# A change to a kernel

A Trainium2 kernel in Tile. Each change is traced through the code before it is run; then its result is given, and at the end why.

## The inputs

From the reference program:

~~~python
kernel_name = 'mk_seq_preln_d1_jaxref_r4_85541d'
_drawn_inputs = setup_inputs
def setup_inputs(seed: int=0):
    np.random.seed(seed)
    _w = jnp.asarray
    def _L0_attn_setup():
        import jax, jax.numpy as jnp
        import numpy as np
        B, T, D, H = (64, 128, 256, 256)
        key = jax.random.key(seed)
        k1, k2, k3 = jax.random.split(key, 3)
        scale = 0.02
        return {'x': jax.random.normal(k1, (B, T, D), dtype=jnp.float32), 'Wi': jax.random.normal(k2, (H, D), dtype=jnp.float32) * scale, 'bi': jnp.zeros((H,), dtype=jnp.float32), 'Wh': jax.random.normal(k3, (H, H), dtype=jnp.float32) * scale, 'bh': jnp.zeros((H,), dtype=jnp.float32)}
    _L0_attn_in = _L0_attn_setup()
    def _L0_ffn_setup():
        import jax, jax.numpy as jnp
        import numpy as np
        B, T, D = (4, 512, 256)
        H, DH, E, SEL = (8, 64, 5, 2)
        def _topk_mask(logits, k):
            _, idx = jax.lax.top_k(logits, k)
            return jnp.sum(jax.nn.one_hot(idx, logits.shape[-1], dtype=logits.dtype), axis=-2)
        key = jax.random.key(seed)
        ks = jax.random.split(key, 7)
        s = 0.02
        x = jax.random.normal(ks[0], (B, T, D), dtype=jnp.float32)
        Wq = jax.random.normal(ks[1], (D, H * DH), dtype=jnp.float32) * s
        Wk = jax.random.normal(ks[2], (D, H * DH), dtype=jnp.float32) * s
        Ws = jax.random.normal(ks[3], (D, H * E), dtype=jnp.float32) * s
        Wd = jax.random.normal(ks[4], (D, H * E), dtype=jnp.float32) * s
        Wv = jax.random.normal(ks[5], (E, D, DH), dtype=jnp.float32) * s
        Wo = jax.random.normal(ks[6], (E, DH, D), dtype=jnp.float32) * s
        return {'x': x, 'Wq': Wq, 'Wk': Wk, 'Ws': Ws, 'Wd': Wd, 'Wv': Wv, 'Wo': Wo}
    _L0_ffn_in = _L0_ffn_setup()
    _d = {'L0_attn_x': _L0_attn_in['x'], 'L0_attn_Wi': _L0_attn_in['Wi'], 'L0_attn_bi': _L0_attn_in['bi'], 'L0_attn_Wh': _L0_attn_in['Wh'], 'L0_attn_bh': _L0_attn_in['bh'], 'L0_ffn_Wq': _L0_ffn_in['Wq'], 'L0_ffn_Wk': _L0_ffn_in['Wk'], 'L0_ffn_Ws': _L0_ffn_in['Ws'], 'L0_ffn_Wd': _L0_ffn_in['Wd'], 'L0_ffn_Wv': _L0_ffn_in['Wv'], 'L0_ffn_Wo': _L0_ffn_in['Wo']}
    _x0 = _d['L0_attn_x']
    _d['L0_attn_x'] = jax.random.normal(jax.random.fold_in(jax.random.key(seed), 1), (2, 2048, 256), dtype=_x0.dtype)
    del _x0
    return _d
def setup_inputs(seed=0):
    import zlib
    import numpy as np
    out = dict(_drawn_inputs(seed))
    spreads = {'L0_attn_bi': (0.0, 0.1), 'L0_attn_bh': (0.0, 0.1)}
    factors = {'L0_ffn_Wq': 8.0,
     'L0_ffn_Wk': 8.0,
     'L0_ffn_Ws': 7.448,
     'L0_ffn_Wd': 5.795,
     'L0_ffn_Wv': 2.752,
     'L0_ffn_Wo': 2.773}
    for name, (base, spread) in spreads.items():
        noise = np.random.default_rng([zlib.crc32(name.encode()), seed]).standard_normal(out[name].shape)
        drawn = base * np.exp(spread * noise) if base else spread * noise
        out[name] = jnp.asarray(drawn.astype(out[name].dtype))
    for name, factor in factors.items():
        out[name] = (out[name] * factor).astype(out[name].dtype)
    return out
~~~

## The kernel

This version passes the check below. Parts that the changes do not touch are left out, as marked.

~~~python
from contextlib import ExitStack
import concourse.bass as bass
import concourse.tile as tile
from concourse import mybir
from concourse.masks import make_identity
from concourse._compat import with_exitstack
F32 = mybir.dt.float32
I32 = mybir.dt.int32
BF16 = mybir.dt.bfloat16
AF = mybir.ActivationFunctionType
ALU = mybir.AluOpType
AX = mybir.AxisListType
P = 128
EPS = 1e-5
PSUM = bass.MemoryType.PSUM
@with_exitstack
def rnn_then_switchhead_kernel(
    ctx: ExitStack,
    tc: tile.TileContext,
    x: bass.AP,
    WiT: bass.AP,
    bi: bass.AP,
# ... lines 23 to 31 left out
):
    nc = tc.nc
    B, T, D = x.shape
    E, _, DH = Wv.shape
    H = Wq.shape[1] // DH
    KC = D // P
    NCH = T // P
    NP = H // 2
    QB = 512
    NQ = T // QB
    QS = QB // P
    ED = E * DH
    HE = H * E
    SCALE = float(DH) ** -0.5
    const = ctx.enter_context(tc.tile_pool(name="const", bufs=1))
    keep = ctx.enter_context(tc.tile_pool(name="keep", bufs=1))
    ep = ctx.enter_context(tc.tile_pool(name="early", bufs=2))
    rw = ctx.enter_context(ExitStack())
    rconst = rw.enter_context(tc.tile_pool(name="rconst", bufs=1))
    xt = []
    for c in range(NCH):
        t = rconst.tile([P, B, D], F32, tag=f"x{c}", name=f"x{c}")
        xt.append(t)
    dram = ctx.enter_context(tc.tile_pool(name="dram", bufs=1, space=bass.MemoryType.DRAM))
    x1d = dram.tile([NCH, P, B, D], F32, name="x1d")
    yd = dram.tile([B, T // 512, P, E, 256], F32, name="yd")
    dT = dram.tile([B, H, T // 512, 2, E, 2, P], BF16, name="dT")
    rd = dram.tile([B * H * (T // 512), P, 4], F32, name="rd")
    xvd = dram.tile([B, NCH // 4, P, 4, DH, E], F32, name="xvd")
    def load_x(c):
        nc.sync.dma_start(
            out=xt[c], in_=x.rearrange("b (n s) d -> s n b d", s=NCH)[c]
        )
    load_x(0)
    wi = rconst.tile([P, KC, D], F32, name="wi")
    wh = rconst.tile([P, KC, D], F32, name="wh")
    bias = rconst.tile([P, 2, KC], F32, name="bias")
    bsum = rconst.tile([P, KC], F32, name="bsum")
# ... lines 70 to 74 left out
    ident = const.tile([P, P], F32, name="ident")
# ... lines 76 to 78 left out
    wvg = const.tile([P, KC, ED + 2 * HE], F32, name="wvg")
# ... lines 80 to 82 left out
    wq = const.tile([P, KC, H * DH], F32, name="wq")
    wk = const.tile([P, KC, H * DH], F32, name="wk")
    wo = const.tile([P, E, D], F32, name="wo")
# ... lines 86 to 94 left out
    ones64 = const.tile([P, DH], F32, name="ones64")
    nc.vector.memset(ones64, 1.0)
    unit = const.tile([P, 1], F32, name="unit")
    nc.vector.memset(unit, 1.0)
    den_low = const.tile([P, B * H * NQ], F32, name="den_low")
    xT_of = [keep.tile([P, KC, T], F32, name=f"xT{b}") for b in range(B)]
    gates_of = [keep.tile([P, NCH, HE], F32, name=f"gates{b}") for b in range(B)]
    masks_of = [keep.tile([P, NCH, HE], F32, name=f"masks{b}") for b in range(B)]
    gl_of = {}
    def new_logits(b, k):
        gl_of[b, k] = keep.tile([P, NCH // 2, 2 * HE], F32, tag=f"gl{k}", name=f"gl{b}_{k}")
    def stats(dst, src):
        nc.vector.bn_stats(dst[0], src)
        nc.vector.bn_aggr(dst[1], dst[0])
    def roots(pool, var, n, nm):
        got = {}
        def begin():
            v = pool.tile([P, n], F32, tag="rt_v", name=f"v{nm}")
            nc.vector.tensor_scalar(v, var, EPS, None, ALU.add)
            half = pool.tile([P, n], I32, tag="rt_i", name=f"i{nm}")
            nc.vector.tensor_scalar(half, v.bitcast(I32), 1, None, ALU.logical_shift_right)
            y = pool.tile([P, n], I32, tag="rt_y", name=f"y{nm}")
            nc.vector.tensor_scalar(y, half, -1.0, float(0x5F3759DF), ALU.mult, ALU.add)
            got["v"], got["y"] = v, y.bitcast(F32)
        def better(k):
            v, y = got["v"], got["y"]
            a = pool.tile([P, n], F32, tag="rt_a", name=f"a{nm}_{k}")
            nc.vector.scalar_tensor_tensor(a, y, -0.5, y, ALU.mult, ALU.mult)
            h = pool.tile([P, n], F32, tag="rt_h", name=f"h{nm}_{k}")
            nc.vector.tensor_tensor(h, a, v, ALU.mult)
            z = pool.tile([P, n], F32, tag="rt_z" if k < 3 else "rt_r", name=f"z{nm}_{k}")
            nc.vector.scalar_tensor_tensor(z, h, 1.5, y, ALU.add, ALU.mult)
            got["y"] = z
        return got, [begin] + [lambda k=k: better(k) for k in range(4)]
    def offset(dst, mean, root):
        nc.vector.scalar_tensor_tensor(dst, mean, -1.0, root, ALU.mult, ALU.mult)
    S = NCH
    NS = P
    rst = rw.enter_context(tc.tile_pool(name="rst", bufs=1))
    xi = rst.tile([P, KC, S, B, NS], F32, name="xi")
    hs = rst.tile([P, KC, S, B, NS], F32, name="hs")
    ends = rst.tile([P, KC, B, NS + 1], F32, name="ends")
    ones = rst.tile([P, 1], F32, name="ones")
    nc.vector.memset(ends, 0.0)
    nc.vector.memset(ones, 1.0)
    HN = NCH // 2
    base = const.tile([P, E], F32, name="base")
    for e in range(E):
        nc.gpsimd.memset(base[:, e : e + 1], float(E - 1 - e))
    def choose(pool, scratch, b, c0, nm):
        G = 8 * 2 * H
        got = {}
        gt = gates_of[b][:, c0 : c0 + 8, :]
        def begin():
            got[0] = pool.tile([P, G, E], F32, tag="rank", bufs=1, name=f"rank{nm}")
            gv = gt
            nc.vector.tensor_scalar(gv, gl_of[b, c0 // HN][:, :, 0:HE], -87.0, None, ALU.max)
            nc.scalar.activation(gv, gv, AF.Exp, scale=-1.0)
            nc.scalar.copy(got[0], base.unsqueeze(1).to_broadcast([P, G, E]))
        def pair(d):
            if d == 1:
                begin()
            rank = got[0]
            g = gl_of[b, c0 // HN].rearrange("p c (g e) -> p (c g) e", e=E)
            w = E - d
            above = scratch([P, G, w], f"ge{nm}_{d}")
            nc.vector.tensor_tensor(above, g[:, :, 0:w], g[:, :, d:], ALU.is_ge)
            nc.vector.tensor_tensor(rank[:, :, d:], rank[:, :, d:], above, ALU.add)
            nc.vector.tensor_tensor(rank[:, :, 0:w], rank[:, :, 0:w], above, ALU.subtract)
        def settle():
            rank = got[0].rearrange("p (c g) e -> p c (g e)", c=8)
            gv = gt
            nc.vector.tensor_scalar(gv, gv, 1.0, None, ALU.add)
            nc.vector.reciprocal(gv, gv)
            nc.vector.scalar_tensor_tensor(gv, rank[:, :, 0:HE], 1.5, gv, ALU.is_lt, ALU.mult)
            nc.vector.tensor_scalar(
                masks_of[b][:, c0 : c0 + 8, :], rank[:, :, HE:], 1.5, None, ALU.is_lt
            )
        return [lambda d=d: pair(d) for d in range(1, E)] + [settle]
    TOL = 4 * 2.0**-23
    S0 = 2
    apart = const.tile([P, 1], F32, name="apart")
    IN = [(0, 2), (2, 2), (4, 4), (8, 4), (12, 4)]
    OUT = [(0, 8), (8, 4), (12, 4)]
    LATE = 12
    late_of = {}
    with tc.tile_pool(name="prep", bufs=2) as pp, tc.tile_pool(
        name="lna", bufs=2
    ) as lnp, tc.tile_pool(name="step", bufs=2) as sp, tc.tile_pool(
        name="ps_f", bufs=2, space=PSUM
    ) as ps_f, tc.tile_pool(name="ps_h", bufs=1, space=PSUM) as ps_h, tc.manual_schedule():
# ... lines 186 to 188 left out
        def measure(c):
            g = group_in[c]
            c0, n = IN[g]
            if c == c0:
                norm_of[g] = [lnp.tile([P, 4, B, 2], F32, tag="mv", name=f"mva{g}")]
            mv = norm_of[g][0]
            for b in range(B):
                st = lnp.tile([P, 6], F32, tag="st", name=f"sta{c}_{b}")
# ... lines 197 to 203 left out
            nb = lnp.tile([P, n * B], F32, tag="nb", name=f"nba{g}")
            offset(nb, mvf[:, :, 0], got["y"])
            norm_of[g] += [got["y"], nb]
        def norm_in(c):
            g = group_in[c]
            _, r, nb = norm_of[g]
            xn = pp.tile([P, B, D], F32, tag="xn", bufs=3, name=f"xn{c}")
            for b in range(B):
                k = (c - IN[g][0]) * B + b
                if b == 0:
                    nc.scalar.activation(
                        xn[:, b, :],
                        xt[c][:, b, :],
                        AF.Identity,
                        scale=r[:, k : k + 1],
                        bias=nb[:, k : k + 1],
                    )
# ... lines 221 to 230 left out
        def turn_in(c):
            xn = made.pop(c)
            tp = ps_f.tile([P, KC, B, P], F32, tag="tp", name=f"tpa{c}")
            for kc in range(KC):
                for b in range(B):
                    nc.tensor.transpose(
                        tp[:, kc, b, :], xn[:, b, kc * P : (kc + 1) * P], ident
                    )
            xnT = pp.tile([P, KC, B, P], F32, tag="xnT", name=f"xnT{c}")
            nc.vector.tensor_copy(xnT, tp)
            made["T", c] = xnT
        def project_in(c):
            xnT = made.pop(("T", c))
            for mc in range(KC):
                px = ps_f.tile([P, B, P], F32, tag="px", name=f"px{c}_{mc}")
# ... lines 246 to 256 left out
        def advance(nm, s, b, prev, h):
            pre = xi[:, :, s, b, :]
            if prev is not None:
                ph = ps_h.tile([P, KC, NS], F32, tag=f"ph{b}", name=f"ph{nm}_{s}_{b}")
# ... lines 261 to 269 left out
                pre = sp.tile([P, KC, NS], F32, tag=f"pre{b}", name=f"pre{nm}_{s}_{b}")
                nc.vector.tensor_tensor(pre, ph, xi[:, :, s, b, :], ALU.add)
            nc.scalar.activation(h, pre, AF.Tanh)
        def step_a(s):
            for b in range(B):
                if s == S - 1:
                    h = ends[:, :, b, 1:]
                else:
                    h = sp.tile([P, KC, NS], F32, tag=f"h{b}", name=f"ha{s}_{b}")
                advance("a", s, b, h_of.get(b), h)
                h_of[b] = h
        def step_b(s):
            for b in range(B):
                prev = ends[:, :, b, 0:NS] if s == 0 else hs[:, :, s - 1, b, :]
                advance("b", s, b, prev, hs[:, :, s, b, :])
# ... lines 285 to 298 left out
        mv2 = lnp.tile([P, NCH, 2], F32, tag="mv2", bufs=1, name="mv2")
        root_of = {}
        def residual(c):
            tp = ps_f.tile([P, B, KC, P], F32, tag="tp", name=f"tpb{c}")
# ... lines 303 to 309 left out
            st = lnp.tile([P, 6], F32, tag="st2", name=f"stb{c}")
# ... lines 311 to 319 left out
            nb = lnp.tile([P, n], F32, tag="nb2", name=f"nbb{g}")
            offset(nb, m[:, :, 0], got["y"])
            root_of[g] = (got["y"], nb)
        def norm(c):
            g = group_out[c]
            r, nb = root_of[g]
            k = c - OUT[g][0]
            if c < LATE:
                if c % 2 == 0:
                    made["n", c // 2] = pp.tile([P, B, D], F32, tag="xn", bufs=3, name=f"xn2_{c}")
                xn = made["n", c // 2][:, c % 2, :]
            else:
                if c % 2 == 0:
                    late_of[c // 2] = ep.tile([P, 2, D], F32, tag="xl", name=f"xl{c}")
                xn = late_of[c // 2][:, c % 2, :]
            if c % 2:
                nc.scalar.activation(
                    xn, xt[c][:, 0, :], AF.Identity, scale=r[:, k : k + 1], bias=nb[:, k : k + 1]
                )
            else:
                eng = nc.gpsimd if c != LATE else nc.vector
                eng.tensor_scalar(
                    xn, xt[c][:, 0, :], r[:, k : k + 1], nb[:, k : k + 1], ALU.mult, ALU.add
                )
        def turn(c):
            xn = made["n", c // 2][:, c % 2, :]
            tp = ps_f.tile([P, KC, P], F32, tag="px", name=f"tpc{c}")
            for kc in range(KC):
                nc.tensor.transpose(tp[:, kc, :], xn[:, kc * P : (kc + 1) * P], ident)
            nc.scalar.copy(xT_of[0][:, :, c * P : (c + 1) * P], tp)
        def compare():
            N = KC * B * NS
            off = pp.tile([P, KC, B, NS], F32, tag="xn", bufs=3, name="off")
            nc.vector.tensor_tensor(off, hs[:, :, S - 1], ends[:, :, :, 1:], ALU.subtract)
            good = pp.tile([P, KC, B, NS], F32, tag="xn", bufs=3, name="good")
            nc.vector.tensor_scalar(good, off, TOL, None, ALU.is_le)
            nc.vector.scalar_tensor_tensor(good, off, -TOL, good, ALU.is_ge, ALU.mult)
            count = sp.tile([P, 1], F32, tag="count", bufs=1, name="count")
            nc.vector.tensor_reduce(
                count, good.rearrange("p c b n -> p (c b n)"), AX.X, ALU.add
            )
            nc.vector.tensor_scalar(apart, count, float(N) - 0.5, None, ALU.is_lt)
        jobs = {}
        for c in range(NCH):
            k = 9 + c // 2 if c < 8 else max(OUT[group_out[c]][0] + OUT[group_out[c]][1] + 1, 9 + c // 2)
            k += (c % 2) if c >= 12 else 0
            jobs.setdefault(k, []).append((norm, c))
            if c < LATE:
                jobs.setdefault(k + 1, []).append((turn, c))
        for k in range(max(jobs) + 1):
            if k < S:
                step_b(k)
            if 1 <= k <= S:
                residual(k - 1)
            for f, c in jobs.get(k, []):
                f(c)
        compare()
    rw.close()
    RUN = 4
    U_T = NCH // 2 // RUN
    LAG = U_T
    RING = RUN * (LAG + 1) + 2
    TINY = 2.0**-60
    att = ctx.enter_context(ExitStack())
    ap = att.enter_context(tc.tile_pool(name="attn", bufs=2))
    ps_s = att.enter_context(tc.tile_pool(name="ps_s", bufs=3, space=PSUM))
    ps_o = att.enter_context(tc.tile_pool(name="ps_o", bufs=1, space=PSUM))
    ps_m = att.enter_context(tc.tile_pool(name="ps_m", bufs=1, space=PSUM))
    ob = ps_o.tile([P, 2, QB // 2], F32, name="ob")
    def misc(shape, nm):
        return ps_m.tile(shape, F32, tag="m", name=nm)
    def wide(nm):
        return ps_s.tile([P, 2, QB], F32, tag="s", name=nm)
    heads = [(b, h) for b in range(B) for h in range(H)]
    units = [(i, n) for i in range(len(heads)) for n in range(NQ)]
    NU = len(units)
    HC = NCH // 2
    NT = NU * HC
    k_of, v_of, q_of, xq_of, y_of = {}, {}, {}, {}, {}
    ring, part_of, low_of, o_of, es_of, pd_of = {}, {}, {}, {}, {}, {}
    R = 32
    QH = QB // 2
    def keys(i, part):
        b, h = heads[i]
        if part == 0:
            k_of[i] = ep.tile([P, HC, P], F32, tag="k", name=f"k{i}")
        pk = wide(f"pk{i}_{part}")[:, 0].rearrange("p (c n) -> p c n", n=P)
        c0 = part * HC
        xc = xT_of[b].rearrange("p k (c o n) -> p k c o n", o=2, n=P)
        for kc in range(KC):
            for g in range(4):
                o, d0 = g // 2, h * DH + g % 2 * R
                nc.tensor.matmul(
                    pk[g * R : (g + 1) * R],
                    lhsT=wk[:, kc, d0 : d0 + R],
                    rhs=xc[:, kc, c0 // 2 : (c0 + HC) // 2, o, :],
                    start=kc == 0,
                    stop=kc == KC - 1,
                    tile_position=(0, g * R),
                )
        nc.scalar.copy(k_of[i][:, c0 // 2 : (c0 + HC) // 2, :], pk)
    def queries(i, part):
        b, h = heads[i]
        pq = wide(f"pq{i}_{part}")[:, 0]
        for kc in range(KC):
            for g in range(4):
                n, d0 = 2 * part + g // 2, h * DH + g % 2 * R
                nc.tensor.matmul(
                    pq[g * R : (g + 1) * R, :],
                    lhsT=wq[:, kc, d0 : d0 + R],
                    rhs=xT_of[b][:, kc, n * QB : (n + 1) * QB],
                    start=kc == 0,
                    stop=kc == KC - 1,
                    tile_position=(0, g * R),
                )
        q = ep.tile([P, QB], F32, tag="q", name=f"q{i}_{part}")
        qs = ep.tile([P, QB], F32, tag="qs", name=f"qs{i}_{part}")
        nc.scalar.mul(q, pq, -SCALE)
        nc.sync.dma_start(out=qs[0:DH, :], in_=q[DH:P, :])
        nc.sync.dma_start(out=qs[DH:P, :], in_=q[0:DH, :])
        q_of[i, 2 * part] = (q, qs)
        q_of[i, 2 * part + 1] = (qs, q)
    def experts(b, j):
        if j % 2 == 0:
            xq_of["x", b] = ap.tile([P, 4, DH, E], F32, tag="xw", name=f"xw{b}_{j}")
        xw = xq_of["x", b]
        pv = wide(f"pv{b}_{j}")
        for o in range(2):
            c = 2 * j + o
            for kc in range(KC):
                nc.tensor.matmul(
                    pv[:, o, 0 : ED + 2 * HE],
                    lhsT=xT_of[b][:, kc, c * P : (c + 1) * P],
                    rhs=wvg[:, kc, :],
                    start=kc == 0,
                    stop=kc == KC - 1,
# ... lines 456 to 468 left out
    def fetch(i, part):
        xq = ap.tile([P, 4, DH, E], F32, tag="xq", bufs=1, name=f"xq{i}_{part}")
        nc.sync.dma_start(out=xq, in_=xvd[heads[i][0], part])
        xq_of[i, part] = xq
    def gate(i, part):
        b, h = heads[i]
        pw = misc([P, 4, E], f"pw{i}_{part}")
        nc.scalar.copy(pw, gates_of[b][:, 4 * part : 4 * part + 4, h * E : (h + 1) * E])
        xq_of["w", i, part] = pw
    def mix(i, part):
        b, h = heads[i]
        if part == 0:
            v_of[i] = ap.tile([P, NCH, DH], F32, tag="v", name=f"v{i}")
        w = gates_of[b][:, 4 * part : 4 * part + 4, h * E : (h + 1) * E]
        tag = "xq" if i == 0 and part % 2 else "pr"
        pr = ap.tile([P, 4, DH, E], F32, tag=tag, bufs=1, name=f"pr{i}_{part}")
        xq = xq_of.pop((i, part))
        if i == 0:
            nc.gpsimd.tensor_tensor(pr, xq, w.unsqueeze(2).to_broadcast([P, 4, DH, E]), ALU.mult)
        else:
            pw = xq_of.pop(("w", i, part))
            nc.vector.tensor_tensor(pr, xq, pw.unsqueeze(2).to_broadcast([P, 4, DH, E]), ALU.mult)
        xq_of["p", i, part] = pr
    def mix_sum(i, part):
        pr = xq_of.pop(("p", i, part))
        nc.vector.tensor_reduce(v_of[i][:, 4 * part : 4 * part + 4, :], pr, AX.X, ALU.add)
    def scores(t):
        i, n = units[t // HC]
        c = t % HC
        ss = wide(f"s{t}")
        for g in range(4):
            for o in range(2):
                half = slice(o * DH, (o + 1) * DH)
                nc.tensor.matmul(
                    ss[g * R : (g + 1) * R, o, :],
                    lhsT=k_of[i][half, c, g * R : (g + 1) * R],
                    rhs=q_of[i, n][o][half, :],
                    start=True,
                    stop=True,
                    tile_position=(o * DH, g * R),
                )
        return ss
    def stage(t, ss):
        u, c = t // HC, t % HC
        if c == 0:
            part_of[u] = ap.tile([P, HC], F32, tag="part", name=f"part{u}")
        p = ap.tile([P, 2, QB], F32, tag="p", bufs=RING, name=f"p{t}")
        nc.vector.tensor_scalar(
            p, ss, 1.0, None, ALU.mult, ALU.min, accum_out=part_of[u][:, c : c + 1]
        )
        ring[t] = p
        if c == HC - 1:
            one = ap.tile([P, 1], F32, tag="one", name=f"one{u}")
            nc.vector.tensor_reduce(one, part_of.pop(u), AX.X, ALU.min)
            part_of["one", u] = one
    def find_low(u):
        pl = misc([P, P], f"pl{u}")
        nc.tensor.transpose(pl, part_of.pop(("one", u)).to_broadcast([P, P]), ident)
        low_of[u] = ap.tile([P, 1], F32, tag="low", name=f"low{u}")
        nc.vector.tensor_reduce(low_of[u], pl, AX.X, ALU.min)
    def exponential(t):
        nc.scalar.activation(ring[t], ring[t], AF.Exp, scale=-1.0, bias=low_of[t // HC])
    def add_up(t):
        u, c = t // HC, t % HC
        half = c // 4
        if c % 4 == 1:
            e = ap.tile([P, 2, QB], F32, tag=f"es{half}", bufs=2 - half, name=f"es{u}_{half}")
            nc.gpsimd.tensor_tensor(e, ring[t], ring[t - 1], ALU.add)
            es_of[u, half] = e
        elif c % 4 == 2:
            e = es_of[u, half]
            nc.gpsimd.tensor_tensor(e, e, ring[t], ALU.add)
        elif c % 4 == 3:
            nc.gpsimd.dma_start(out=es_of[u, half], in_=ring[t], accum_op=ALU.add)
    def join(u):
        e = es_of[u] = es_of.pop((u, 0))
        nc.gpsimd.tensor_tensor(e, e, es_of.pop((u, 1)), ALU.add)
        nc.gpsimd.tensor_tensor(e[:, 0], e[:, 0], e[:, 1], ALU.add)
    def products(t):
        u, c = t // HC, t % HC
        i, _ = units[u]
        if c == 0:
            o_of[u] = ob[:, 0]
        for o in range(2):
            for g in range(2):
                nc.tensor.matmul(
                    o_of[u][g * DH : (g + 1) * DH, :],
                    lhsT=v_of[i][:, 2 * c + o, :],
                    rhs=ring[t][:, o, g * QH : (g + 1) * QH],
                    start=c == 0 and o == 0,
                    stop=c == HC - 1 and o == 1,
                )
        ring.pop(t)
    def take(u):
        os = ap.tile([P, QH], F32, tag="os", name=f"os{u}")
        nc.scalar.copy(os, o_of.pop(u))
        o_of["s", u] = os
    def add_den(pd, src, begin, end):
        n = src.shape[1]
        for o in range(n):
            for g in range(2):
                nc.tensor.matmul(
                    pd[g * DH : (g + 1) * DH, :],
                    lhsT=ones64,
                    rhs=src[:, o, g * QH : (g + 1) * QH],
                    start=begin and o == 0,
                    stop=end and o == n - 1,
                    tile_position=(0, g * DH),
                )
    def den_place(u):
        if u not in pd_of:
            pc = misc([P, QB], f"pc{u}")
            pd_of[u] = (pc[:, 0:QH], pc[:, QH:])
        return pd_of[u][0]
    def denominator(u):
        pc = wide(f"pc{u}")[:, 0, 0 : 2 * P]
        eq = es_of.pop(u)[:, 0].rearrange("p (g r s) -> p g s r", g=4, r=R)
        for g in range(4):
            nc.tensor.matmul(
                pc[g * R : (g + 1) * R, 0:P],
                lhsT=ones64[:, 0:R],
                rhs=eq[:, g],
                start=True,
                stop=True,
                tile_position=(0, g * R),
            )
        pd_of[u] = pc
    def mask_turn(b, k):
        pm = misc([P, QB], f"pm{b}_{k}")[0 : 2 * HE].rearrange("q (j n) -> q j n", n=P)
        for j in range(4):
            c = k * HN + 2 * j
            nc.tensor.transpose(
                pm[:, j, :], masks_of[b][:, c : c + 2, :].rearrange("p c g -> p (c g)"), ident
            )
        mb = ap.tile([2 * HE, 4, P], BF16, tag="xn2", bufs=1, name=f"mb{b}_{k}")
        nc.scalar.copy(mb, pm)
        for j in range(4):
            for o in range(2):
                nc.sync.dma_start(
                    out=dT[b, :, 2 * k + j // 2, j % 2, :, o, :],
                    in_=mb[o * HE : (o + 1) * HE, j, :],
                )
    def mask_fetch(u):
        i, n = units[u]
        b, h = heads[i]
        tag = "pr" if u == NU - 1 else "mT"
        mT = ap.tile([P, E, QH], BF16, tag=tag, bufs=1, name=f"mT{u}")
        for g in range(2):
            row = dT[b, h, n, g].rearrange("e s p -> e (s p)")
            nc.sync.dma_start(
                out=mT[g * DH : (g + 1) * DH],
                in_=row.unsqueeze(0).to_broadcast([DH, E, QH]),
            )
        o_of["m", u] = mT
    def weigh(u):
        pc = pd_of.pop(u)
        pd, pt = pc[:, 0:P], pc[:, P:]
        pr = pt.rearrange("p (s r) -> p s r", r=R)[:, :, 0]
        nc.vector.transpose(pt, pd)
        nc.vector.tensor_scalar(
            pr, pr, TINY, None, ALU.max, ALU.min, accum_out=den_low[:, u : u + 1]
        )
        rc = ap.tile([P, 4], F32, tag="rc", name=f"rc{u}")
        nc.vector.reciprocal(rc, pr)
        nc.sync.dma_start(out=rd[u], in_=rc)
        rb = ap.tile([P, QH], F32, tag="rb", bufs=1, name=f"rb{u}")
        row = rd[u].rearrange("p s -> (p s)")
        for g in range(2):
            nc.sync.dma_start(
                out=rb[g * DH : (g + 1) * DH],
                in_=row[g * QH : (g + 1) * QH].unsqueeze(0).to_broadcast([DH, QH]),
            )
        o_of["r", u] = rb
    def scale(u):
        pb = ob[:, 1]
        nc.scalar.copy(pb, o_of.pop(("r", u)))
        pd_of[u] = (None, pb)
    def divide(u):
        pb = pd_of[u][1]
        nc.vector.tensor_tensor(pb, o_of.pop(("s", u)), pb, ALU.mult)
    def weigh_last(u):
        pd, po = pd_of[u]
        nc.vector.tensor_scalar(
            pd, pd, TINY, None, ALU.max, ALU.min, accum_out=den_low[:, u : u + 1]
        )
        nc.vector.reciprocal(pd, pd)
        nc.vector.tensor_tensor(po, o_of.pop(("s", u)), pd, ALU.mult)
    def masked(u, s0, s1):
        po = pd_of[u][1]
        w = slice(s0 * P, s1 * P)
        if s0 == 0:
            o_of["p", u] = ap.tile([P, E, QH], F32, tag="pro", name=f"pro{u}")
        nc.vector.tensor_tensor(
            o_of["p", u][:, :, w],
            po[:, w].unsqueeze(1).to_broadcast([P, E, (s1 - s0) * P]),
            o_of["m", u][:, :, w],
            ALU.mult,
        )
        if s1 == 2:
            pd_of.pop(u)
    def gather(u):
        i, n = units[u]
        b, h = heads[i]
        my = o_of.pop(("p", u))
        if h == 0:
            nc.sync.dma_start(out=yd[b, n], in_=my)
        else:
            nc.gpsimd.dma_start(out=yd[b, n], in_=my, accum_op=ALU.add)
    def recall(u):
        b, n = heads[units[u][0]][0], units[u][1]
        if u == NU - 1:
            y_of[b, n] = ap.tile([P, E, QH], F32, tag="xq", bufs=1, name=f"y{b}_{n}")
        else:
            y_of[b, n] = ap.tile([P, E, QH], F32, tag="xw", name=f"y{b}_{n}")
        nc.sync.dma_start(out=y_of[b, n], in_=yd[b, n])
    def join_last(u):
        b, n = heads[units[u][0]][0], units[u][1]
        y = y_of[b, n]
        nc.vector.tensor_tensor(y, y, o_of.pop(("p", u)), ALU.add)
    mv2 = ap.tile([P, NCH, 2], F32, tag="mv2", bufs=1, name="mv2b")
    later_of = {}
    def x_fetch(j, nm):
        xs = ep.tile([P, 2, D], F32, tag="xl", name=f"xs{nm}{j}")
        nc.sync.dma_start(
            out=xs, in_=x1d[2 * j : 2 * j + 2, :, 1, :].rearrange("c p d -> p c d")
        )
        later_of[nm, j] = xs
    def x_stats(c):
        st = ap.tile([P, 6], F32, tag="st2", name=f"st2_{c}")
        stats((st, mv2[:, c, :]), later_of["m", c // 2][:, c % 2, :])
    root_got, root_ops = roots(ap, mv2[:, :, 1], NCH, "c")
    def x_offset():
        nb = ap.tile([P, NCH], F32, tag="nb2", bufs=1, name="nb2b")
        offset(nb, mv2[:, :, 0], root_got["y"])
        root_got["nb"] = nb
    def x_norm(j):
        xs = later_of.pop(("n", j))
        xn = ap.tile([P, 2, D], F32, tag="xn2", bufs=1, name=f"xn2b_{j}")
        for o in range(2):
            c = 2 * j + o
            nc.scalar.activation(
                xn[:, o, :],
                xs[:, o, :],
                AF.Identity,
                scale=root_got["y"][:, c : c + 1],
                bias=root_got["nb"][:, c : c + 1],
            )
        later_of["x", j] = xn
    def x_turn(b, j):
        xn = later_of.pop(("x", j)) if b else late_of[j]
        tp = wide(f"tpd{b}_{j}")[:, :, 0 : KC * P].rearrange("p o (k n) -> p o k n", n=P)
        for o in range(2):
            for kc in range(KC):
                nc.tensor.transpose(tp[:, o, kc, :], xn[:, o, kc * P : (kc + 1) * P], ident)
        nc.scalar.copy(
            xT_of[b][:, :, 2 * j * P : (2 * j + 2) * P].rearrange("p k (o n) -> p o k n", n=P), tp
        )
    z_of = {}
    def rows_out(x, b, n, j):
        c0 = n * QS + j
        return x[c0 : c0 + QS // 2 + 1 : QS // 2].rearrange("c p d -> p c d")
    def fetch_out(b, n, j):
        z = ap.tile([P, 2, D], F32, tag="z", name=f"z{b}_{n}_{j}")
        nc.sync.dma_start(out=z, in_=rows_out(x1d[:, :, b, :], b, n, j))
        z_of[b, n, j] = z
    def project(pz, y, j, begin, end):
        for e in range(E):
            for g in range(2):
                half = slice(g * DH, (g + 1) * DH)
                nc.tensor.matmul(
                    pz[:, g, 0:D],
                    lhsT=y[half, e, j * P : (j + 1) * P],
                    rhs=wo[half, e, :],
                    start=begin and e == 0,
                    stop=end and e == E - 1,
                    tile_position=(g * DH, 0),
                )
    def finish_out(pz, b, n, j):
        z = z_of.pop((b, n, j))
        nc.vector.tensor_tensor(z, pz[:, :, 0:D], z, ALU.add)
        nc.sync.dma_start(
            out=rows_out(out[b].rearrange("(n s) d -> s n d", s=NCH), b, n, j), in_=z
        )
    def project_out(b, n, j):
        pz = wide(f"pz{b}_{n}_{j}")
        project(pz, y_of[b, n], j, True, True)
        finish_out(pz, b, n, j)
    head, mid, one, two, vec = {}, {}, {}, {}, {}
    def at(table, W, f, *a):
        table.setdefault(W, []).append(lambda: f(*a))
    H_W = NQ * U_T
    for k in range(2):
        if k:
            for part in range(2):
                at(vec, k, mix_sum, 0, part)
        for f in choose(ap, misc, 0, k * HN, f"a{k}"):
            at(vec, k, f)
        for part in range(2 * k, 2 * k + 2):
            at(vec, k, mix, 0, part)
            if k:
                at(vec, k + 1, mix_sum, 0, part)
    for i, (b, h) in enumerate(heads):
        W0 = i * H_W
        if i > 0:
            at(one, W0 - 6, keys, i, 0)
            at(one, W0 - 4, keys, i, 1)
            at(one, W0 - 2, queries, i, 0)
        if i > 0:
            at(one, W0, queries, i, 1)
        else:
            at(one, 0, keys, 0, 1)
        for part in range(4):
            if i > 0:
                W = max(3, W0 - 6 + 2 * part)
                at(two if W == 3 else head, W - 1, fetch, i, part)
                at(one, W, gate, i, part)
                at(vec, W, mix, i, part)
                at(vec, W, mix_sum, i, part)
            else:
                if part:
                    at(one, part // 2, experts, 0, 2 * part)
                    at(one, part // 2, experts, 0, 2 * part + 1)
    at(one, 1, queries, 0, 1)
    for c in range(NCH):
        at(vec, 5 + c, x_stats, c)
    for j in range(NCH // 2):
        at(head, 3 + 2 * j, x_fetch, j, "m")
        at(head, 22 + 2 * j, x_fetch, j, "n")
        at(one, 25 + 2 * j, x_norm, j)
        at(two, 26 + 2 * j, x_turn, 1, j)
        at(two, 27 + 2 * j, experts, 1, j)
    for j, f in enumerate(root_ops + [x_offset]):
        at(vec, 21 + j // 2, f)
    for k in range(2):
        for j, f in enumerate(choose(ap, misc, 1, k * HN, f"b{k}")):
            at(vec, 35 + 10 * k + 2 * j, f)
    for b in range(B):
        for k in range(2):
            at(one, (46 if b else 2) + (10 if b else 1) * k, mask_turn, b, k)
    for u, (i, n) in enumerate(units):
        b, h = heads[i]
        W = U_T * u + LAG
        if u == NU - 1:
            continue
        at(head, W, find_low, u)
        at(mid, W + 2, join, u)
        at(one, W + 3, denominator, u)
        at(vec, W + 3, weigh, u)
        at(one, W + 4, scale, u)
        at(vec, W + 4, divide, u)
        at(head, W + 4, mask_fetch, u)
        at(vec, W + 5, masked, u, 0, 2)
        if h < H - 1:
            at(one, W + 6, gather, u)
        else:
            at(head, W + 4, recall, u)
            at(vec, W + 6, join_last, u)
            for j in range(2):
                at(head, W + 5 + j, fetch_out, b, n, j)
                at(two, W + 6 + j, project_out, b, n, j)
    def check():
        worst = ap.tile([P, 1], F32, tag="one", name="worst")
        nc.vector.tensor_reduce(worst, den_low, AX.X, ALU.min)
        low = ap.tile([P, 1], F32, tag="low", name="low_den")
        nc.vector.tensor_scalar(low, worst, TINY, None, ALU.is_le)
        nc.vector.tensor_tensor(low, low, apart, ALU.add)
        pf = ps_m.tile([1, 1], F32, tag="m", name="pf")
        nc.tensor.matmul(pf, lhsT=low, rhs=unit, start=True, stop=True)
        redo = ap.tile([1, 1], I32, tag="redo", name="redo")
        nc.vector.tensor_scalar(redo, pf, 0.5, None, ALU.is_gt)
        return redo
    with tc.manual_schedule():
        keys(0, 0)
        queries(0, 0)
        experts(0, 0)
        experts(0, 1)
        for j in sorted(late_of):
            x_turn(0, j)
        last = NU - 1
        b, n = heads[units[last][0]][0], units[last][1]
        NW = NT // RUN
        for W in range(NW + LAG):
            new = [t for t in range(RUN * W, RUN * (W + 1)) if t < NT]
            old = [t for t in range(RUN * (W - LAG), RUN * (W - LAG + 1)) if t >= 0]
            for f in head.pop(W, []):
                f()
            if W == NW:
                recall(last)
                mask_fetch(last)
                find_low(last)
            for t in old:
                exponential(t)
                if t % RUN == RUN - 1:
                    for f in mid.pop(W, []):
                        f()
                if t // HC < last or t % HC < HC // 2:
                    add_up(t)
            for t in new:
                stage(t, scores(t))
            for f in mid.pop(W, []):
                f()
            for f in one.pop(W, []):
                f()
            for t in old:
                if t // HC == last and t % HC >= HC // 2:
                    add_den(den_place(last), ring[t], t % HC == HC // 2, False)
                products(t)
            if old and W % U_T:
                take(old[0] // HC)
            for f in vec.pop(W, []):
                f()
            for f in two.pop(W, []):
                f()
        add_den(den_place(last), es_of.pop((last, 0)), False, True)
        def rest(W):
            for table in (head, one, vec, two):
                for f in table.pop(W, []):
                    f()
        W = NW + LAG
        rest(W)
        weigh_last(last)
        for j in range(2):
            masked(last, j, j + 1)
        pz = [wide(f"pz{b}_{n}_{j}") for j in range(2)]
        for j in range(2):
            project(pz[j], y_of[b, n], j, True, False)
        while head or one or two or vec:
            W += 1
            rest(W)
        for j in range(2):
            fetch_out(b, n, j)
        for j in range(2):
            project(pz[j], o_of["p", last], j, False, True)
            finish_out(pz[j], b, n, j)
        redo = check()
    flag = nc.values_load(redo[0:1, 0:1], min_val=0, max_val=1)
    att.close()
    gd = dram.tile([P, NCH, B, 2 * HE], F32, name="gd")
    with tc.If(flag > 0):
        with tc.tile_pool(name="fr", bufs=1) as fr, tc.tile_pool(
            name="f2", bufs=2
        ) as f2, tc.tile_pool(name="ps_x", bufs=2, space=PSUM) as ps_x:
            def bank(shape, nm):
                return ps_x.tile(shape, F32, tag="x", name=nm)
            wia = fr.tile([P, KC, D], F32, name="wia")
            wha = fr.tile([P, KC, D], F32, name="wha")
            ba = fr.tile([P, 2, KC], F32, name="ba")
            bs = fr.tile([P, KC], F32, name="bs")
# ... lines 917 to 922 left out
            xia = fr.tile([P, KC, S, B, NS], F32, name="xia")
            hsa = fr.tile([P, KC, S, B, NS], F32, name="hsa")
            first_h = fr.tile([P, KC, B, NS + 1], F32, name="first_h")
            nc.vector.memset(first_h, 0.0)
            def rows_of(c, nm):
                xa = f2.tile([P, B, D], F32, tag="xa", name=f"xa{nm}{c}")
                nc.sync.dma_start(out=xa, in_=x.rearrange("b (n s) d -> s n b d", s=NCH)[c])
                return xa
            def normal(xa, nm):
                mv = f2.tile([P, B, 2], F32, tag="mva", name=f"mv{nm}")
                for b in range(B):
                    st = f2.tile([P, 6], F32, tag="sta", name=f"st{nm}_{b}")
# ... lines 935 to 938 left out
                xn = f2.tile([P, B, D], F32, tag="xna", name=f"xn{nm}")
# ... lines 940 to 949 left out
            for c in range(NCH):
# ... lines 951 to 957 left out
                xnT = f2.tile([P, KC, B, P], F32, tag="xnTa", name=f"xnTf{c}")
# ... lines 959 to 972 left out
            with tc.For_i(0, NS, 1):
                for st in range(S):
                    for b in range(B):
# ... lines 976 to 986 left out
                        pre = f2.tile([P, KC, NS], F32, tag="prea", name=f"pref{st}_{b}")
# ... lines 988 to 990 left out
            for k in range(2):
                for b in range(B):
                    new_logits(b, k)
                    for c in range(k * HN, (k + 1) * HN):
                        xa = f2.tile([P, D], F32, tag="xb", name=f"xb{b}_{c}")
# ... lines 996 to 1005 left out
                        mv = f2.tile([P, 1, 2], F32, tag="mvb", name=f"mvg{b}_{c}")
                        st = f2.tile([P, 6], F32, tag="stb", name=f"stg{b}_{c}")
# ... lines 1008 to 1011 left out
                        xn = f2.tile([P, D], F32, tag="xnb", name=f"xng{b}_{c}")
# ... lines 1013 to 1040 left out
                        xe = f2.tile([P, DH, E], F32, tag="xe", name=f"xe{b}_{c}")
# ... lines 1042 to 1045 left out
        with tc.tile_pool(name="rows", bufs=1) as rows, tc.tile_pool(
            name="row2", bufs=2
        ) as row2, tc.tile_pool(name="ps_a", bufs=1, space=PSUM) as ps_a, tc.tile_pool(
            name="ps_b", bufs=2, space=PSUM
        ) as ps_b:
            for b in range(B):
                nc.sync.dma_start(out=gd[:, :, b, 0:HE], in_=gates_of[b])
                nc.sync.dma_start(out=gd[:, :, b, HE:], in_=masks_of[b])
                ya = rows.tile([P, NCH, E, DH], F32, tag="ya", name=f"ya{b}")
                nc.vector.memset(ya, 0.0)
                with tc.For_i(0, H, 1) as h:
                    wqk = rows.tile([P, 2, KC, DH], F32, tag="wqk", name=f"wqk{b}")
                    gv = rows.tile([P, NCH, E], F32, tag="gv", name=f"gv{b}")
                    gm = rows.tile([P, NCH, E], F32, tag="gm", name=f"gm{b}")
                    for j, W in enumerate((Wq, Wk)):
# ... lines 1061 to 1063 left out
                        )
                    with nc.allow_non_contiguous_dma(reason="gates of one head"):
                        nc.sync.dma_start(out=gv, in_=gd[:, :, b, bass.ds(h * E, E)])
                        nc.sync.dma_start(out=gm, in_=gd[:, :, b, bass.ds(h * E + HE, E)])
                    va = rows.tile([P, NCH, DH], F32, tag="va", name=f"va{b}")
                    for part in range(4):
                        xa = rows.tile([P, 4, DH, E], F32, tag="xa", name=f"xa{b}_{part}")
                        nc.sync.dma_start(out=xa, in_=xvd[b, part])
                        pa = rows.tile([P, 4, DH, E], F32, tag="pa", name=f"pa{b}_{part}")
# ... lines 1073 to 1079 left out
                    qk = rows.tile([DH, 2, NQ * QB], F32, tag="qk", name=f"qk{b}")
                    for j, f in enumerate((SCALE, 1.0)):
                        for n in range(NQ):
                            pj = ps_b.tile([DH, QB], F32, tag="pj", name=f"pj{b}_{j}_{n}")
                            for kc in range(KC):
                                nc.tensor.matmul(
                                    pj,
                                    lhsT=wqk[:, j, kc, :],
                                    rhs=xT_of[b][:, kc, n * QB : (n + 1) * QB],
                                    start=kc == 0,
                                    stop=kc == KC - 1,
                                )
                            nc.scalar.mul(qk[:, j, n * QB : (n + 1) * QB], pj, f)
                    for c in range(NCH):
                        sa = ps_a.tile([P, NQ * QB], F32, tag="sa", name=f"sa{b}_{c}")
                        for n in range(NQ):
                            nc.tensor.matmul(
                                sa[:, n * QB : (n + 1) * QB],
                                lhsT=qk[:, 0, c * P : (c + 1) * P],
                                rhs=qk[:, 1, n * QB : (n + 1) * QB],
                                start=True,
                                stop=True,
                            )
                        ma = row2.tile([P, 1], F32, tag="ma", name=f"ma{b}_{c}")
                        nc.vector.tensor_reduce(ma, sa, AX.X, ALU.max)
                        na = row2.tile([P, 1], F32, tag="na", name=f"na{b}_{c}")
                        nc.vector.tensor_scalar(na, ma, -1.0, None, ALU.mult)
                        ea = row2.tile([P, NQ * QB], F32, tag="ea", name=f"ea{b}_{c}")
                        nc.scalar.activation(ea, sa, AF.Exp, bias=na)
                        da = row2.tile([P, 1], F32, tag="da", name=f"da{b}_{c}")
                        nc.vector.tensor_reduce(da, ea, AX.X, ALU.add)
                        oa = ps_a.tile([P, DH], F32, tag="oa", name=f"oa{b}_{c}")
                        for j in range(NCH):
                            pt = ps_b.tile([P, P], F32, tag="pj", name=f"pt{b}_{c}_{j}")
                            nc.tensor.transpose(pt, ea[:, j * P : (j + 1) * P], ident)
                            eT = row2.tile([P, P], F32, tag="eT", name=f"eT{b}_{c}_{j}")
# ... lines 1116 to 1123 left out
                        ra = row2.tile([P, 1], F32, tag="ra", name=f"ra{b}_{c}")
                        nc.vector.reciprocal(ra, da)
                        mra = row2.tile([P, E], F32, tag="mra", name=f"mra{b}_{c}")
                        nc.vector.tensor_scalar(mra, gm[:, c, :], ra, None, ALU.mult)
                        pra = row2.tile([P, E, DH], F32, tag="pra", name=f"pra{b}_{c}")
# ... lines 1129 to 1135 left out
                for c in range(NCH):
                    yTa = row2.tile([DH, E, P], F32, tag="yTa", name=f"yTa{b}_{c}")
                    za = row2.tile([P, D], F32, tag="za", name=f"za{b}_{c}")
                    nc.sync.dma_start(out=za, in_=x1d[c, :, b, :])
                    for e in range(E):
                        pya = ps_b.tile([DH, P], F32, tag="pj", name=f"pya{b}_{c}_{e}")
                        nc.tensor.transpose(pya, ya[:, c, e, :], ident)
                        nc.scalar.copy(yTa[:, e, :], pya)
                    pza = ps_a.tile([P, D], F32, tag="oa", name=f"pza{b}_{c}")
# ... lines 1145 to 1166 left out
):
# ... lines 1168 to 1185 left out
    for name, a in ins.items():
        a = np.ascontiguousarray(a)
        arrays[f"in_{name}"] = a
        args.append(
            nc.dram_tensor(f"in_{name}", a.shape, mybir.dt.from_np(a.dtype), kind="ExternalInput").ap()
        )
    o = nc.dram_tensor("out_0", tuple(L0_attn_x.shape), F32, kind="ExternalOutput").ap()
# ... lines 1193 to 1197 left out
~~~

## The check

Each version is built for the chip and then run in the instruction-level simulator with its race detector on. The run must end, and the outputs must be finite and agree with the reference within bounds. A version can fail by a data race, a semaphore race, a deadlock, NaN or inf, wrong values, a read of memory that it has not written, or a refusal by the build. The simulator fills memory that was never written with NaN and refuses most reads of bytes that still belong to an earlier tile. Tile gives a tile its slot at its first write; tiles of one tag take their slots in the order in which the code first writes them, while other ready work may be reordered; a deadlock over slots is found when the kernel is built. The race detector takes semaphore waits and drains, with what follows from them, as order. Queue order serves between TensorE's matmuls and transposes, except in the row-tile case below; on another engine it does not order a compute instruction's write after an earlier compute instruction's read, whatever the distance. It also counts as data races, when nothing orders them, two engines on one PSUM bank and 32-partition quadrant, reads included; two matmuls from different row tiles of one tiling mode into one bank and quadrant; and two Pool instructions in which different Q7 cores both read or both write the same 16 partitions, the cores being counted from each operand's start partition. A wait on an engine's compute instruction covers its earlier compute instructions. Most reads of SBUF or PSUM bytes last written under another tensor's name are refused, padding included.

## Change 1, to the kernel above

~~~diff
--- before.py
+++ after.py
@@ -385,7 +385,6 @@
     ps_s = att.enter_context(tc.tile_pool(name="ps_s", bufs=3, space=PSUM))
     ps_o = att.enter_context(tc.tile_pool(name="ps_o", bufs=1, space=PSUM))
     ps_m = att.enter_context(tc.tile_pool(name="ps_m", bufs=1, space=PSUM))
-    ob = ps_o.tile([P, 2, QB // 2], F32, name="ob")
     def misc(shape, nm):
         return ps_m.tile(shape, F32, tag="m", name=nm)
     def wide(nm):
@@ -548,7 +547,7 @@
         u, c = t // HC, t % HC
         i, _ = units[u]
         if c == 0:
-            o_of[u] = ob[:, 0]
+            o_of[u] = ps_o.tile([P, QH], F32, tag="o", name=f"o{u}")
         for o in range(2):
             for g in range(2):
                 nc.tensor.matmul(
@@ -560,7 +559,7 @@
                 )
         ring.pop(t)
     def take(u):
-        os = ap.tile([P, QH], F32, tag="os", name=f"os{u}")
+        os = ap.tile([P, QH], F32, tag="os", bufs=3, name=f"os{u}")
         nc.scalar.copy(os, o_of.pop(u))
         o_of["s", u] = os
     def add_den(pd, src, begin, end):
@@ -631,6 +630,7 @@
         rc = ap.tile([P, 4], F32, tag="rc", name=f"rc{u}")
         nc.vector.reciprocal(rc, pr)
         nc.sync.dma_start(out=rd[u], in_=rc)
+    def spread(u):
         rb = ap.tile([P, QH], F32, tag="rb", bufs=1, name=f"rb{u}")
         row = rd[u].rearrange("p s -> (p s)")
         for g in range(2):
@@ -640,7 +640,7 @@
             )
         o_of["r", u] = rb
     def scale(u):
-        pb = ob[:, 1]
+        pb = misc([P, QH], f"pb{u}")
         nc.scalar.copy(pb, o_of.pop(("r", u)))
         pd_of[u] = (None, pb)
     def divide(u):
@@ -801,7 +801,7 @@
         at(vec, 21 + j // 2, f)
     for k in range(2):
         for j, f in enumerate(choose(ap, misc, 1, k * HN, f"b{k}")):
-            at(vec, 35 + 10 * k + 2 * j, f)
+            at(vec, 36 + 10 * k + 2 * j, f)
     for b in range(B):
         for k in range(2):
             at(one, (46 if b else 2) + (10 if b else 1) * k, mask_turn, b, k)
@@ -813,11 +813,12 @@
         at(head, W, find_low, u)
         at(mid, W + 2, join, u)
         at(one, W + 3, denominator, u)
+        at(one, W + 5, scale, u)
+        at(vec, W + 5, divide, u)
+        at(vec, W + 5, masked, u, 0, 2)
         at(vec, W + 3, weigh, u)
-        at(one, W + 4, scale, u)
-        at(vec, W + 4, divide, u)
+        at(head, W + 4, spread, u)
         at(head, W + 4, mask_fetch, u)
-        at(vec, W + 5, masked, u, 0, 2)
         if h < H - 1:
             at(one, W + 6, gather, u)
         else:
~~~

### Trace

1. The hunks, in order.
- Hunk 1 removes `ob`, one PSUM tile of [128, 2, 256] fp32, which is 2 KiB or one bank in `ps_o`.
- Hunk 2: `products` takes a fresh tile per unit, tag "o", [128, 256] fp32, in `ps_o` (bufs=1).
- Hunk 3: tag "os" in `ap` goes from 2 to 3 slots, 1 KiB more per partition.
- Hunk 4: the `rb` fetch from `rd[u]` leaves `weigh` and becomes `spread`.
- Hunk 5: `pb` in `scale` becomes a `misc` tile, tag "m" of `ps_m`, one slot.
- Hunk 6: the batch-1 `choose` jobs move one window later.
- Hunk 7: `scale` and `divide` move from offset +4 to +5, `spread` enters `head` at +4, and the three +5 jobs are registered before `weigh`.

2. Constants. T=2048, NCH=16, H=8, NQ=4, HC=8, NU=64, NT=512, RUN=4, U_T=2, LAG=2, NW=128, H_W=8. Unit u has base W=2u+2. So `find_low` runs at 2u+2, `join` and `take` at 2u+4 and 2u+3, `denominator` and `weigh` at 2u+5, `spread` and `mask_fetch` at 2u+6, `scale`, `divide`, `masked` at 2u+7, `gather` at 2u+8. Order inside a window: head, exponentials, stage, mid, one, products, take, vec, two.

3. PSUM space. `ps_s` is 3 × 4 KiB = 6 banks, tag "o" pads 1 KiB to one bank, and tag "m" has a largest printed tile of [128, 512] fp32, one bank. `pb` is 1 KiB and fits that slot. The total stays at 8 banks.

4. Tag "o". Unit u writes in windows 2u+2 and 2u+3, and `take(old[0] // HC)` reads it in the odd window 2u+3. Unit u+1 first writes in 2u+4, after that read. Each of g=0, 1 opens with `start=c == 0 and o == 0` on partitions 0-63 and 64-127. The Trainium skill, "PSUM — Partial Sum Buffer", states that the first matmul clears bits only on the quadrants it writes, so the two groups do not disturb each other. All 128 × 256 elements are written before `nc.scalar.copy(os, ...)`.

5. Tag "os". os(u) is written in 2u+3 and last read by `divide` in the vec part of 2u+7. `take` in 2u+5 and 2u+7 writes os(u+1) and os(u+2) before that read: three live tiles, three slots. os(u+3) comes in 2u+9. At the end os(61), os(62), os(63) are written at 125, 127, 129 and read at 129, 131 and in `weigh_last`; os(63) takes the slot of os(60), freed at 127.

6. `rb` (bufs=1) and dictionary keys. rb(u) is written in head 2u+6, after `weigh(u)` stored `rd[u]` in vec 2u+5, and is read by `scale` in one 2u+7. rb(u+1) follows at 2u+8. `pd_of[u]` is set by `denominator`, popped by `weigh` at 2u+5, set by `scale` and popped by `masked` at 2u+7. In vec of 2u+7 the order is divide(u), masked(u), weigh(u+1), since unit u registers first. `mT` keeps its span, 2u+6 to 2u+7.

7. Tag "m", even windows. Question: is a second "m" tile first written while an earlier one still has readers behind it? `find_low` writes and reads `pl` within head. `gate(i, part)` writes `pw` in one at W0−6+2·part, which is even for i≥2 and for parts 1-3 of i=1, and `mix` reads it in vec of the same window. `pb` lives only in odd windows 7 to 131, from one to vec. The one odd `gate` is i=1, part 0, at `max(3, 2)` = 3, before the first `scale` at 7. `mask_turn` runs at 2, 3, 46, 56, never in an odd window from 7 on. No overlap here.

8. Tag "m" and `choose`. `pair(d)` writes `above` from `scratch` = `misc` in vec. Originally the windows were 35+10k+2j, odd, and these jobs are registered before the unit loop, so `above` would have been written between `scale` and `divide`. The new windows are 36, 38, 40, 42, 44 and 46, 48, 50, 52, 54, all even. In an even window `pw` is written in one; in vec the head loop registers `mix` first, so `pw` is consumed before `above` is written. Window 42, for example: gate(6,0), mix(6,0), pair(4). Closed by registration order.

9. Does the later `choose` still precede its readers? `gates_of[1]` chunks 0-7 settle at 44, chunks 8-15 at 54. Head i=8 has W0=64 and gates at 58 to 64. `mask_turn(1,0)` at 46 reads masks settled at 44; `mask_turn(1,1)` at 56 reads masks settled in vec 54. The logits come from `experts(1, j)` at 27+2j: j=3 at 33 before 36, j=7 at 41 before 46. The logit writes in `experts` are left out. At 46 and 56 `pm` is read by `nc.scalar.copy(mb, pm)` inside `mask_turn`, so it closes at once; `gate` is registered earlier, though: at 46, gate(6,2) (W0=48, 42+4) writes `pw` in one, then `mask_turn` writes `pm`, while `mix` reads `pw` in vec. This pairing is unchanged by the diff. `pm` waits for `mix` on VectorE; `mix` needs only `pw` and `xq` from head 45. Between them on TensorE come `products`, which vec jobs ahead of `mix` do not need, since `mix` is registered first. No cycle. What follows in vec 46 is now pair(1), written after `pm` and released through ScalarE's copy, which precedes `take`-free window code; `begin` on ScalarE comes after that copy. It resolves.

10. The tail. Window 129 is NW+1, the last of the loop. There old = 508..511, unit 63, with t % 8 = 4..7. In one 129: scale(61) (2·61+7=129) writes pb61 into the single "m" slot. Then `add_den(den_place(last), ring[t], ...)` creates `pc63 = misc([P, QB])` and TensorE first writes it, which needs pb61 released. The readers of pb61 are divide(61) and masked(61) in vec 129. divide(61) needs os(61), taken at 125, and nothing from products of 129. So pb61 releases, with TensorE stalled meanwhile, and pc63 gets the slot.

11. After the loop. pc63 stays live until `weigh_last(last)` and `masked(last, ...)`. `rest(130)` runs spread(62), mask_fetch(62), and for u=61 (h=7) join_last. Then `weigh_last` and both `masked(last)` are emitted, the last readers of pc63. Only afterwards does the `while` loop reach 131, where scale(62) writes pb62. In the original scale(62) ran at 130 into `ob`; now it runs after pc63's readers. masked(63) reads mT63, tag "pr", fetched at 128, and writes pro63, tag "pro", 2 slots: pro61 is read by join_last at 130, pro63 is written next and held until the final `project`, pro62 at 131 takes pro61's slot. The same order held before, as masked(62) was at 131. weigh(62) at 129 fills `den_low[:, 62]`. pb62 is released at 131 and `pf` follows in `check`.

12. Wide slots in the tail: two `pz` tiles are held while project_out(62) at 132, 133 uses the third; unchanged, and masked(62) at 131 does not need one.

13. Legality and races. `scale` writes fp32 into PSUM from ScalarE; `divide` has one PSUM input and `masked` one. `pb` is now its own tile, and slot reuse is ordered by release. The SBUF total cannot be formed from the printed lines; growth is 1 KiB.

14. Weighing. No traced step gives a certain fault. The riskiest new access is pb61 sharing the single "m" slot with pc63 in window 129, closed because `divide` reads only `o_of.pop(("s", u))` from window 125, and pb62 comes after `masked(last, j, j + 1)`. The remaining risk is the extra 1 KiB of SBUF. The version is expected to pass.

Verdict before the run: it passes the check (chance of passing: 77 in 100).

### Result

The version passed the check. It also gave the right result on a Trainium2 chip.

## Why change 1 passed

A near version deadlocked:

~~~text
DeadlockException: Deadlock detected!
Tile geb0_1_5259 (needed by I-5260, InstTensorTensor from kernel.py::161) is waiting for a slot of tag 'm' of pool 'ps_m' (bufs=1); all of that tag's slots are held by pb14_5230.
If the tiles on a line above must be live at the same time, raise bufs= for their tag or give some of them another tag.
  line 1194, in kernel: with tile.TileContext(nc) as tc:
~~~

From that version to this one:

~~~diff
--- before.py
+++ after.py
@@ -802,5 +802,5 @@
     for k in range(2):
         for j, f in enumerate(choose(ap, misc, 1, k * HN, f"b{k}")):
-            at(vec, 35 + 10 * k + 2 * j, f)
+            at(vec, 36 + 10 * k + 2 * j, f)
     for b in range(B):
         for k in range(2):
~~~

The weak point is the single slot of tag "m" in `ps_m` (bufs=1), which `pb = misc([P, QH], f"pb{u}")` now shares. The rule comes from Tile's slot allocation, and the message confirms it: a new "m" tile cannot be written until every reader of the holder is done.

`pb` of unit u is written in `one` of window 2u+7 and read by `divide` and `masked` in `vec` of the same odd window. The `choose` jobs are registered before the unit loop, so within a window they come ahead of `divide` and `masked` in `vec`.

The near version has `at(vec, 35 + 10 * k + 2 * j, f)`. For u=14 the window is 35, which also holds `pair(1)` for "b0". Its `tensor_tensor(above, ...)` on VectorE needs the slot that pb14 holds, while the VectorE readers of pb14 are emitted after it under `manual_schedule`. The message names this pair: geb0_1 waits and pb14 holds. In the starting kernel the odd windows were safe, because `pb` was `ob[:, 1]` in `ps_o`.

`36 + 10 * k + 2 * j` moves the jobs to the even windows 36 to 54, where no `pb` is live. There `mix` is registered earlier and reads `pw` before `above` is written. The near version's deadlock arose at build time, so no program reached a chip.

The trace in hindsight. Step 8 decided it: it saw that odd windows put `above` between `scale` and `divide`, which is the pair in the message.

Step 7: "`pb` lives only in odd windows 7 to 131, from one to vec" is true. In window 129 the first write of pc63 is emitted between scale(61) and its readers in `vec` and waits for the slot; step 10 treats this. The closing "No overlap here" of step 7 is too wide: in windows 3, 46 and 56 `mask_turn` emits its write of `pm` while `pw` still waits for `mix` in `vec`. Step 9 works this through for 46, and the diff does not change the pairing. Step 2 gives the order inside a window wrongly: the `mid` jobs are popped inside the loop over `old`, at `t % RUN == RUN - 1`, so `join` is emitted before `stage`, not after it. This does not touch tag "m".

Step 9 rested on the logit writes left out of `experts`. The result settles the 1 KiB of SBUF left open in step 13, the pb61 and pc63 handover of step 10, and the tail order of step 11.

To carry over. When a tile is moved onto a one-slot tag, list every window in which it is live and check that no other tile of that tag is first written ahead of its readers on the same engine, taking job registration order into account.
